# A change to a kernel

A Trainium2 kernel in raw Bass. Each change is traced through the code before it is run; then its result is given, and at the end why.

## The inputs

From the reference program:

~~~python
kernel_name = 'mk_adj_ffn_d1_adj_r2_0c1cb7'
~~~

The reference program's inputs, by name, type and shape:

~~~text
x: float32 [8192, 128]
adj: float32 [8192, 8192]
L0_gnn_W: float32 [128, 128]
L0_ffn_W_fx: float32 [512, 128]
L0_ffn_b_fx: float32 [512]
L0_ffn_W_x: float32 [512, 128]
L0_ffn_b_x: float32 [512]
L0_ffn_W_slice: float32 [64, 64]
L0_ffn_b_slice: float32 [64]
L0_ffn_temperature: float32 [1, 8, 1, 1]
L0_ffn_hy_in_w: float32 [1168, 512]
L0_ffn_hy_conv_w: float32 [640, 3]
L0_ffn_hy_conv_b: float32 [640]
L0_ffn_hy_dt_bias: float32 [8]
L0_ffn_hy_A_log: float32 [8]
L0_ffn_hy_D: float32 [8]
L0_ffn_hy_fcD_w: float32 [8, 512]
L0_ffn_hy_norm_w: float32 [512]
L0_ffn_hy_out_w: float32 [512, 512]
L0_ffn_out_w: float32 [128, 512]
L0_ffn_out_b: float32 [128]
~~~

## The kernel

This version passes the check below. Parts that the changes do not touch are left out, as marked.

~~~python
from collections import namedtuple
from contextlib import ExitStack, contextmanager
import concourse.bass as bass
from concourse import mybir
ALU = mybir.AluOpType
ACT = mybir.ActivationFunctionType
AX = mybir.AxisListType
F32 = mybir.dt.float32
F32R = mybir.dt.float32r
P = 128
D = 128
CH = 512
T4 = CH // P
RING = 4
H = 8
HD = 64
G = 64
HG = H * G
INNER = H * HD
NS = 64
CONV = INNER + 2 * NS
KW = 3
PROJ = 2 * INNER + 2 * NS + 2 * H
LN_EPS = 1e-5
EXP_MAX = 88.0
DECAY_MIN = -1.0e4
Chunk = namedtuple("Chunk", "n m J k last")
Seg = namedtuple("Seg", "rounds chunks")
class Steps:
    def __init__(self, sem, names):
        self.sem, self.names = sem, names.split()
    def value(self, name, rnd=0):
        return rnd * len(self.names) + self.names.index(name) + 1
def wait_step(eng, steps, name, rnd=0):
    eng.wait_ge(steps.sem, steps.value(name, rnd))
# ... lines 36 to 45 left out
def plan_first_reading(blocks):
    plan, n, m = [], 0, 0
    groups = blocks // RING
    for K in range(blocks):
# ... lines 50 to 58 left out
        segs, k = [], 0
        for part in parts:
            looped = len(parts) > 1 and part is parts[1]
            chunks = []
# ... lines 63 to 74 left out
def plan_second_reading(blocks, n, m):
    plan = []
    for I in reversed(range(blocks - 1)):
        a, b = divmod(I, RING)
        segs = []
        straight = RING - 1 - b
        if straight:
            segs.append(Seg(1, [Chunk(n + i, m + i, I + 1 + i, i, False) for i in range(straight)]))
# ... lines 83 to 88 left out
        for k in parts:
            if k:
                segs.append(Seg(k, [Chunk(n + i, m + i, RING * (a + 1 + done) + i, straight + RING * done + i if k == 1 else None, False)
                                    for i in range(RING)]))
                n, m, done = n + RING * k, m + RING * k, done + k
        plan.append((I, segs))
    return plan, n, m
def gnn_slice_ffn(nc, x, adj, gnn_W, W_fx, b_fx, W_x, b_x, W_slice, b_slice, temperature, in_w, conv_w,
                  conv_b, dt_bias, A_log, Dp, fcD_w, norm_w, hy_out_w, out_w, out_b, out):
    N = x.shape[0]
    BL = N // CH
    TILES = N // P
    first_plan, n1, m1 = plan_first_reading(BL)
    second_plan, n2, m2 = plan_second_reading(BL, n1, m1)
    contracted_at = {}
    for segs in first_plan:
        for seg in segs:
            for r in range(seg.rounds):
# ... lines 107 to 112 stand in the diff
    SLICE_ALONE = TILES - 6
    LATE = SLICE_ALONE - 3
    M0 = m1
    N0 = n1
    def sliced(m_base):
        i = m_base - M0
        k = i // 2
        return k if i > 0 and i % 2 == 1 and k < SLICE_ALONE else None
    with ExitStack() as ctx:
        def sb(name, shape, dt=F32):
            return ctx.enter_context(nc.sbuf_tensor(name, shape, dt))
        def psum(name, shape):
            return ctx.enter_context(nc.psum_tensor(name, shape, F32))
        def sem(name):
            return ctx.enter_context(nc.semaphore(name))
        turned = [psum(f"turned{i}", [P, 2 * CH]) for i in range(2)]
        acc = psum("acc", [P, CH])
        bank_a = psum("bank_a", [P, CH])
        bank_b = psum("bank_b", [P, CH])
        bank_c = psum("bank_c", [P, CH])
# ... lines 133 to 135 left out
        sup = sb("sup", [P, TILES, D])
# ... lines 137 to 143 left out
        lnx = sb("lnx", [P, T4, D])
        lnxT = sb("lnxT", [P, CH])
        logit = sb("logit", [P, 2, HG])
        expd = sb("expd", [P, 2, HG])
        sw = sb("sw", [P, 2, HG])
        w_raw = sw
        in_wT = sb("in_wT", [P, INNER // P, PROJ])
        hy_outT = sb("hy_outT", [P, INNER // P, INNER])
        W_fxT = sb("W_fxT", [P, INNER])
        out_wT = sb("out_wT", [P, INNER // P, D])
        fcD_T = sb("fcD_T", [P, INNER // P, H])
        gnn_WT = sb("gnn_WT", [P, D])
        W_logT = sb("W_logT", [P, HG])
        b_log = sb("b_log", [P, HG])
        ident = sb("ident", [P, P])
        ones = sb("ones", [P, 1])
        row_st = lnxT
        nat = lnx
# ... lines 162 to 166 left out
        mv = sb("mv", [P, T4, 2])
        sd = sb("sd", [P, T4])
        rstd4 = sb("rstd4", [P, T4])
# ... lines 170 to 175 stand in the diff
        mx = sb("mx", [P, H])
        neg_mx = sb("neg_mx", [P, 2, H])
        den = sb("den", [P, 2, H])
        rden = sb("rden", [P, 2, H])
        sw_sum = sb("sw_sum", [P, HG])
        temp = sb("temp", [P, H])
        rtemp = sb("rtemp", [P, H])
        bsl = sb("bsl", [P, G])
        out_bc = sb("out_bc", [P, 1])
        sw_dram = nc.dram_tensor("sw_dram", [N, HG], F32, kind="Internal").ap()
# ... lines 186 to 194 left out
        row_done = sem("row_done")
# ... lines 196 to 198 left out
        logits_in = sem("logits_in")
# ... lines 200 to 203 left out
        prep_v = Steps(sem("prep_v"), "stats aggr eps rstd norm")
        prep_a = Steps(sem("prep_a"), "sqrt")
        prep_t = Steps(sem("prep_t"), "support")
        deg_v = Steps(sem("deg_v"), "rows one inv scaled")
        deg_a = Steps(sem("deg_a"), "sqrt")
        fin_v = Steps(sem("fin_v"), "add relu x1 stats aggr eps")
        fin_t = Steps(sem("fin_t"), "turned")
# ... lines 211 to 216 left out
        sm_done = Steps(sem("sm_done"), "bias max neg")
# ... lines 218 to 220 left out
        sw_done = Steps(sem("sw_done"), "weights total")
# ... lines 222 to 224 left out
        set_v = Steps(sem("set_v"), "tmax tinv bx_wide wslT wlog blog_sum blog")
        set_t = Steps(sem("set_t"), "wslT wlog blog")
        units = [("in", in_w[r * P:min((r + 1) * P, PROJ), :], min(P, PROJ - r * P),
                  in_wT[:, :, r * P:min((r + 1) * P, PROJ)]) for r in range(-(-PROJ // P))]
        units += [("ho", hy_out_w[r * P:(r + 1) * P, :], P, hy_outT[:, :, r * P:(r + 1) * P])
                  for r in range(INNER // P)]
# ... lines 231 to 237 left out
        for K in range(BL):
            if K + 1 < BL:
                c_uses.append(("x", K + 1))
# ... lines 241 to 248 stand in the diff
        supf = sup[:, :, :].rearrange("p t d -> p (t d)")
        regions = [[ap, 0, size] for ap, size in (
            (supf, TILES * D), (logit[:, :, :].rearrange("p a g -> p (a g)"), 2 * HG),
            (expd[:, :, :].rearrange("p a g -> p (a g)"), 2 * HG))]
        def tmp(parts, *shape):
# ... lines 254 to 256 left out
            region = next(r for r in regions if r[1] + size <= r[2])
# ... lines 258 to 262 left out
        L = G
        KC = INNER // P
        TTs = tmp(P, HG)
        snorm = tmp(L, H)
        snorm_e = tmp(L, H)
        rsnorm = tmp(L, H)
        b_fx_w = sb("b_fx_w", [L, INNER])
        norm_ww = sb("norm_ww", [L, INNER])
        st_b = tmp(L, H, HD)
        st_s = st_b
        u_tok = tmp(L, INNER)
        uT = tmp(P, KC, L)
        z_tok = tmp(L, INNER)
        z_e = tmp(L, INNER)
        z_1 = z_e
        gate = tmp(L, INNER)
        CK = KC + 2
        cpad = tmp(P, CK, L + 2)
        cva = tmp(P, CK, L)
        cvb = tmp(P, CK, L)
        cvc = tmp(P, CK, L)
        cve = tmp(P, CK, L)
        xT = tmp(P, CK, L)
        conv_ws = sb("conv_ws", [P, CK, KW])
        conv_bs = sb("conv_bs", [P, CK])
        Cpad = tmp(NS, L + 2)
        x_tok = tmp(L, INNER)
        dtr = tmp(L, 2, H)
        dta = tmp(L, 2, H)
        dtb = tmp(L, 2, H)
        dtc = tmp(L, 2, H)
        dtd = tmp(L, 2, H)
        dtm = tmp(L, 2, H)
        dt = tmp(L, 2, H)
        dec = tmp(L, 2, H)
        decm = tmp(L, 2, H)
        dt_bw = sb("dt_bw", [L, H])
        a_lw = sb("a_lw", [L, H])
        a_cl = tmp(L, H)
        a_ex = tmp(L, H)
        Dw = sb("Dw", [L, H])
        seg_rhs = [tmp(L, H, L) for _ in range(2)]
        dec_e = [tmp(L, H, L) for _ in range(2)]
        cb = [tmp(L, L) for _ in range(2)]
        cbh = [tmp(L, H, L) for _ in range(2)]
        dmix = dec_e
        dsum = dec_e[0]
        fcd = tmp(L, H)
        xf = u_tok.rearrange("p (h c) -> p h c", h=H)
        y_s = z_tok
        yg = ygn = ygw = y_s
        ygs = sb("ygs", [L, 1])
        ygm = sb("ygm", [L, 1])
        ygq = sb("ygq", [L, 1])
        ygr = sb("ygr", [L, 1])
        ygT = tmp(P, KC, L)
# ... lines 319 to 331 stand in the diff
        y_out = [sem(f"y_out{i}") for i in range(2)]
        o_col = logit
        y_row = expd
# ... lines 335 to 341 left out
        fin_m = [m1] + [segs[-1].chunks[-1].m + RING * (segs[-1].rounds - 1) + 1 for _, segs in second_plan]
        fin_xt = [sum(1 for m in range(m1, fm + 1) if sliced(m) is not None) for fm in fin_m]
# ... lines 344 to 346 left out
        tiny = [
            (temp[:, :], wide(temperature.rearrange("a h b c -> (a h b c)"), P)),
            (b_xT[:, :], b_x.rearrange("(h c) -> c h", c=HD)),
            (bsl[:, :], wide(b_slice, P)),
# ... lines 351 to 353 left out
            (dt_bw[:, :], wide(dt_bias, L)),
            (a_lw[:, :], wide(A_log, L)),
            (Dw[:, :], wide(Dp, L)),
            (conv_ws[:, 0:KC, :], conv_w[0:INNER, :].rearrange("(k p) w -> p k w", p=P)),
            (conv_ws[0:NS, KC:CK, :], conv_w[INNER:CONV, :].rearrange("(k p) w -> p k w", p=NS)),
            (conv_bs[:, 0:KC], conv_b[0:INNER].rearrange("(k p) -> p k", p=P)),
            (conv_bs[0:NS, KC:CK], conv_b[INNER:CONV].rearrange("(k p) -> p k", p=NS)),
        ]
        TINY_FIRST = 3
# ... lines 363 to 365 left out
        def _(sp):
# ... lines 367 to 381 left out
            sp.dma_start(lnx[:, 1, :], gnn_W).then_inc(setup_in, 16)
            sp.dma_start(w_sl, W_slice).then_inc(setup_in, 16)
            sp.dma_start(w_x_c, W_x.rearrange("(h c) d -> c h d", c=HD)).then_inc(setup_in, 16)
            load_x(0)
            with nc.allow_non_contiguous_dma(reason="512 biases, turned"):
                for dst, src in tiny[:TINY_FIRST]:
                    sp.dma_start(dst, src).then_inc(logits_in, 16)
# ... lines 389 to 435 left out
        def _(pe):
            def turn(n, m, h, g=0):
# ... lines 438 to 441 left out
                for s in range(2):
                    for t in range(T4):
                        at = s * CH + t * P
                        col = (2 * h + s) * P
                        ins = pe.transpose(turned[h][:, at:at + P], a_ring[:, n % RING, t, col:col + P], ident[:, :])
                ins.then_inc(t_done, 1)
            def contract(m, h, first, last, g=0, stat_hi=None, stat_lo=None, into=acc):
                pe.wait_ge(lo_done, lin(2 * m + h + 1, 2 * RING, g))
                slot = 2 * (m % 2) + h
                sh = s_hi[:, m % 2] if stat_hi is None else stat_hi
                sl = s_lo[:, m % 2] if stat_lo is None else stat_lo
# ... lines 453 to 463 left out
            def chunk_sums(c, last, n_next, g=0):
                for h in range(2):
                    if n_next is not None:
# ... lines 467 to 474 stand in the diff
                    pe.wait_ge(c_copied, use)
                for t in range(T4):
                    ins = pe.transpose(bank_c[0:cols, t * P:t * P + k], src(t), ident[0:k, 0:k])
                ins.then_inc(c_filled, 1)
            def turn_x(K):
                wait_step(pe, prep_v, "norm", K)
                weights_turned(c_use(("x", K)), lambda t: lnx[:, t, :], P, P)
            def support(K):
# ... lines 483 to 485 left out
                bank = (bank_a, bank_b)[K % 2]
                for t in range(T4):
                    ins = pe.matmul(bank[:, t * D:(t + 1) * D], lnxT[:, t * P:(t + 1) * P], gnn_WT[:, :],
                                    start=True, stop=True)
                ins.then_inc(prep_t.sem, 1)
# ... lines 491 to 505 stand in the diff
                    k = units[u][2]
                    pe.wait_ge(w_landed[u % 2], 16 * (u // 2 + 1))
                    weights_turned(c_use(("w", u)), lambda t: w_raw[0:k, u % 2, t * P:(t + 1) * P], k, P)
            turn_x(0)
# ... lines 510 to 516 stand in the diff
                    with rounds(pe, seg.rounds) as g:
# ... lines 518 to 525 stand in the diff
                            if c.k == 1 and K < BL - 1:
                                support(K + 1)
                            if c.k in (1, 2):
                                turn_weights(K, c.k - 1)
            def finish(f):
# ... lines 531 to 533 left out
                else:
                    wait_step(pe, fin_v, "add", f - 1)
                    if fin_xt[f]:
                        pe.wait_ge(xtc_done, fin_xt[f])
                for t in range(T4):
                    ins = pe.transpose(bank_a[:, t * D:(t + 1) * D], row_st[:, t * P:(t + 1) * P], ident[:, :])
                ins.then_inc(fin_t.sem, 1)
            def slice_step(k, fins, g=0):
                R2 = RING // 2
                if 0 <= k < TILES:
                    pe.wait_ge(xa_done, lin(k + 1, R2, g))
                    wait_step(pe, fin_v, "add", fins - 1)
                    if k >= 1:
                        pe.wait_ge(xtc_done, lin(k, R2, g))
                    pe.transpose(bank_a[:, 0:P], xn_a[:, k % 2, :], ident[:, :]).then_inc(xt_done, 1)
                q = k - 1
                if 0 <= q < TILES:
# ... lines 551 to 553 left out
                    pe.matmul(bank_c[:, :], xnT[:, q % 2, :], W_logT[:, :], start=True, stop=True).then_inc(lg_done, 1)
                q = k - 5
                if 0 <= q < TILES:
                    pe.wait_ge(sw_done.sem, lin(sw_done.value("weights", q), 2 * R2, g))
                    pe.wait_ge(xb_done, lin(q + 1, R2, g))
                    pe.matmul(bank_b[:, :], xn_b[:, q % 2, :], sw[:, q % 2, :], start=(q == 0), stop=(q == TILES - 1),
# ... lines 560 to 567 stand in the diff
                            last = i == len(segs) - 1 and j == len(seg.chunks) - 1
                            chunk_sums(c, last, None if last and I == 0 else c.n + 1, g)
                            k = sliced(c.m)
                            if k is not None:
                                slice_step(k, fins, g)
                            if c.k == 0:
                                finish(fins)
                                fins += 1
            slice_step(SLICE_ALONE, fins)
            finish(fins)
            fins += 1
            for k in range(SLICE_ALONE + 1, SLICE_LAST + 1):
                slice_step(k, fins)
            def inc(ins):
                ins.then_inc(MIX_T.sem, 1)
            pe.wait_ge(tt_done, TILES)
            wait_step(pe, sw_done, "total", TILES - 1)
            for h in range(H):
                ins = pe.matmul(bank_a[0:G, h:h + 1], sw_sum[:, h * G:(h + 1) * G], ones[:, 0:1], start=True, stop=True)
            inc(ins)
            wait_step(pe, MIX_A, "TT")
            for h in range(H):
                ins = pe.matmul(bank_c[0:G, h * HD:(h + 1) * HD], TTs[:, h * G:(h + 1) * G],
                                W_fxT[:, h * HD:(h + 1) * HD], start=True, stop=True)
            inc(ins)
            wait_step(pe, MIX_V, "u")
            for c in range(KC):
# ... lines 595 to 600 stand in the diff
                                    uT[:, c, :], start=(c == 0), stop=(c == KC - 1))
            inc(ins)
            for k in range(2):
                for c in range(KC):
                    w0 = 2 * INNER + k * NS
# ... lines 606 to 629 stand in the diff
            inc(ins)
# ... lines 631 to 636 stand in the diff
                                start=True, stop=True)
            inc(ins)
            wait_step(pe, MIX_V, "ygw")
            for c in range(KC):
                ins = pe.transpose(bank_b[:, c * L:(c + 1) * L], ygw[:, c * P:(c + 1) * P], ident[0:L, 0:L])
            inc(ins)
            wait_step(pe, MIX_V, "ygTc")
            for k in range(KC):
                for c in range(KC):
                    ins = pe.matmul(bank_a[:, k * L:(k + 1) * L], hy_outT[:, c, k * P:(k + 1) * P], ygT[:, c, :],
                                    start=(c == 0), stop=(c == KC - 1))
            inc(ins)
            wait_step(pe, MIX_V, "bd1")
            for k in range(KC):
                ins = pe.matmul(bank_c[:, k * D:(k + 1) * D], bd[:, k, :], out_wT[:, k, :], start=True, stop=True)
            inc(ins)
            def back(r, g=0):
# ... lines 654 to 656 left out
                for t in range(T4):
                    ins = pe.transpose(bank_a[:, t * D:(t + 1) * D], o_col[:, r % 2, t * P:(t + 1) * P], ident[:, :])
# ... lines 659 to 668 left out
            wait_step(pe, MIX_V, "mlo")
# ... lines 670 to 678 left out
        def _(act):
            def high(m, h, g=0):
# ... lines 681 to 683 left out
                act.activation(hi[:, 2 * (m % 2) + h, :], turned[h][:, :], ACT.Copy).then_inc(hi_done, 1)
# ... lines 685 to 712 left out
            def save_sums(K):
                act.wait_ge(mm_done, 2 * (first_plan[K][-1].chunks[-1].m + 1))
                act.activation(rows[:, BL - 1 - K, :], acc[:, :], ACT.Copy).then_inc(row_done, 1)
# ... lines 716 to 746 left out
            def slice_step(k, g=0):
                R2 = RING // 2
                if 0 <= k < TILES:
# ... lines 750 to 752 left out
                    act.activation(xnT[:, k % 2, :], bank_a[:, 0:P], ACT.Copy).then_inc(xtc_done, 1)
                q = k - 2
                if 0 <= q < TILES:
# ... lines 756 to 758 left out
                    for h in range(H):
                        ins = act.activation(expd[:, q % 2, h * G:(h + 1) * G], logit[:, q % 2, h * G:(h + 1) * G],
                                             ACT.Exp, bias=neg_mx[:, q % 2, h:h + 1], accum_out=den[:, q % 2, h:h + 1])
                    ins.then_inc(exp_done, 1)
            for I, segs in second_plan:
                for seg in segs:
                    with rounds(act, seg.rounds) as g:
                        for c in seg.chunks:
# ... lines 767 to 769 left out
                            if c.m == M0:
                                save_sums(BL - 1)
                            k = sliced(c.m - 1)
                            if k is not None:
# ... lines 774 to 776 left out
            def inc(ins):
                ins.then_inc(MIX_A.sem, 1)
            act.wait_ge(tt_done, TILES)
# ... lines 780 to 798 stand in the diff
            inc(act.activation(ygq[:, :], ygm[:, :], ACT.Sqrt))
            wait_step(act, MIX_T, "M")
            inc(act.activation(m_hi[:, :], bank_c[:, :], ACT.Copy))
            def finish_columns(r, g=0):
# ... lines 803 to 805 left out
                act.activation(o_col[:, r % 2, :], (acc, bank_c)[r % 2][:, :], ACT.Identity, bias=out_bc[:, 0:1])\
# ... lines 807 to 820 left out
        def _(dve):
            def rest(m, h, g=0):
                dve.wait_ge(hi_done, lin(2 * m + h + 1, 2 * RING, g))
                slot = 2 * (m % 2) + h
                dve.tensor_tensor(lo[:, slot, :], turned[h][:, :], hi[:, slot, :], ALU.subtract).then_inc(lo_done, 1)
            def row_sums(c, g=0):
                dve.wait_ge(a_in[c.n % RING], lin(16 * (c.n // RING + 1), 16, g))
                dve.tensor_reduce(part[:, 2:T4, bass.ds(lin(c.J, RING, g), 1)],
                                  a_ring[:, c.n % RING, 2:T4, :], AX.X, ALU.add).then_inc(dve_sum, 1)
            def prepare(K):
# ... lines 831 to 839 left out
                dve.tensor_scalar(mv[:, :, 1], mv[:, :, 1], LN_EPS, None, ALU.add).then_inc(prep_v.sem, 1)
                wait_step(dve, prep_a, "sqrt", K)
                dve.reciprocal(rstd4[:, :], sd[:, :]).then_inc(prep_v.sem, 1)
                wait_step(dve, prep_v, "rstd", K)
                if K >= 1:
# ... lines 845 to 851 stand in the diff
                ins.then_inc(prep_v.sem, 1)
            def degrees(K):
                dve.wait_ge(act_sum, BL * (K + 1))
                dve.wait_ge(dve_sum, BL * (K + 1))
                dve.tensor_reduce(rsum[:, :], part[:, :, :], AX.X, ALU.add).then_inc(deg_v.sem, 1)
                wait_step(dve, deg_v, "rows", K)
                dve.tensor_scalar(rsum[:, :], rsum[:, :], 1.0, None, ALU.add).then_inc(deg_v.sem, 1)
                wait_step(dve, deg_a, "sqrt", K)
                dve.reciprocal(dcol[:, K * T4:(K + 1) * T4], rsq[:, :]).then_inc(deg_v.sem, 1)
                wait_step(dve, deg_v, "inv", K)
                wait_step(dve, prep_t, "support", K)
                bank = (bank_a, bank_b)[K % 2]
# ... lines 864 to 887 stand in the diff
                    prepare(K + 1)
                for seg in segs:
                    with rounds(dve, seg.rounds) as g:
                        for c in seg.chunks:
                            row_sums(c, g)
                            if c.last:
                                degrees(K)
# ... lines 895 to 900 stand in the diff
                    dve.tensor_copy(row_st[:, :], rows[:, f, :]).then_inc(fin_sums, 1)
                else:
                    dve.wait_ge(mm_done, 2 * fin_m[f])
                    dve.tensor_tensor(row_st[:, :], acc[:, :], rows[:, f, :], ALU.add).then_inc(fin_sums, 1)
            def finish_rows(f):
                I = BL - 1 - f
                wait_step(dve, fin_t, "turned", f)
                dve.tensor_tensor(nat[:, :, :], bank_a[:, :].rearrange("p (t d) -> p t d", t=T4),
                                  sup[:, I * T4:(I + 1) * T4, :], ALU.add).then_inc(fin_v.sem, 1)
                wait_step(dve, fin_v, "add", f)
                dve.scalar_tensor_tensor(out=nat[:, :, :], in0=nat[:, :, :], scalar=0.0,
                                         in1=dcol[:, I * T4:(I + 1) * T4].unsqueeze(2).to_broadcast([P, T4, D]),
                                         op0=ALU.max, op1=ALU.mult).then_inc(fin_v.sem, 1)
# ... lines 914 to 916 left out
                dve.tensor_tensor(x1[:, f * T4:(f + 1) * T4, :], nat[:, :, :], x_in[:, i % 2], ALU.add)\
                    .then_inc(fin_v.sem, 1)
            def finish_stats(f):
# ... lines 920 to 928 left out
                dve.tensor_scalar(mvx[:, f * T4:(f + 1) * T4, 1], mvx[:, f * T4:(f + 1) * T4, 1], LN_EPS, None, ALU.add)\
                    .then_inc(fin_v.sem, 1)
            def slice_logits(k, g=0):
                R2 = RING // 2
                q = k - 1
                if 0 <= q < TILES:
# ... lines 935 to 938 left out
                    dve.tensor_tensor(logit[:, q % 2, :], bank_c[:, :], b_log[:, :], ALU.add).then_inc(sm_done.sem, 1)
# ... lines 940 to 944 left out
                    dve.tensor_scalar(neg_mx[:, q % 2, :], mx[:, :], -1.0, None, ALU.mult).then_inc(sm_done.sem, 1)
            def slice_rows(k, g=0, count=1):
                R2 = RING // 2
                q = k + 1
                if 0 <= q < TILES:
# ... lines 950 to 953 left out
                    dve.tensor_scalar(xn_a[:, q % 2, :], x1[:, bass.ds(ti, 1), :].rearrange("p a d -> p (a d)"),
                                      mvx[:, bass.ds(ti, 1), 0], rstd[:, bass.ds(ti, 1)],
                                      ALU.subtract, ALU.mult).then_inc(xa_done, 1)
                q = k - 3
                if 0 <= q < TILES:
# ... lines 959 to 962 left out
                    dve.reciprocal(rden[:, q % 2, :], den[:, q % 2, :]).then_inc(rd_done, 1)
                    if q >= 2:
                        dve.wait_ge(tt_done, lin(q - 1, R2, g))
                    dve.tensor_scalar(xn_b[:, q % 2, :], x1[:, bass.ds(ti, 1), :].rearrange("p a d -> p (a d)"),
                                      mvx[:, bass.ds(ti, 1), 0], rstd[:, bass.ds(ti, 1)],
                                      ALU.subtract, ALU.mult).then_inc(xb_done, 1)
# ... lines 969 to 996 left out
            def V(name):
                wait_step(dve, MIX_V, name)
            def Aw(name):
                wait_step(dve, MIX_A, name)
            def Tw(name):
                wait_step(dve, MIX_T, name)
            order = iter(MIX_V.names)
            def inc(name, ins):
                assert next(order) == name, name
                ins.then_inc(MIX_V.sem, 1)
            def bc(ap, shape):
                return ap.unsqueeze(2).to_broadcast(shape)
            inc("gpad", dve.memset(cpad, 0.0))
            inc("C0", dve.memset(Cpad, 0.0))
            inc("C1", dve.memset(ygs[:, :], 0.0))
            dve.wait_ge(tiny_in, TINY)
            Tw("snorm")
            dve.tensor_scalar(a_cl, a_lw[:, :], EXP_MAX, None, ALU.min)
            inc("snorm", dve.tensor_copy(snorm, bank_a[0:L, 0:H]))
            V("snorm")
            inc("snorm_e", dve.tensor_scalar(snorm_e, snorm, 1e-5, None, ALU.add))
            V("snorm_e")
            inc("rsnorm", dve.reciprocal(rsnorm, snorm_e))
            inc("st_b", dve.tensor_tensor(st_b, b_fx_w[:, :].rearrange("p (h c) -> p h c", h=H),
                                          bc(snorm, [L, H, HD]), ALU.mult))
            V("st_b")
            Tw("st")
            inc("st_s", dve.tensor_tensor(st_s, bank_c[0:L, :].rearrange("p (h c) -> p h c", h=H), st_b, ALU.add))
            V("st_s")
# ... lines 1026 to 1031 stand in the diff
            inc("bpad", dve.tensor_copy(cpad[0:NS, KC:, 2:], acc[0:NS, 0:2 * L].rearrange("p (k l) -> p k l", k=2)))
            V("bpad")
            inc("c0", dve.tensor_tensor(cva, cpad[:, :, 0:L], bc(conv_ws[:, :, 0], [P, CK, L]), ALU.mult))
            inc("c1", dve.tensor_tensor(cvb, cpad[:, :, 1:L + 1], bc(conv_ws[:, :, 1], [P, CK, L]), ALU.mult))
            inc("c2", dve.tensor_tensor(cvc, cpad[:, :, 2:L + 2], bc(conv_ws[:, :, 2], [P, CK, L]), ALU.mult))
            V("c2")
            inc("c01", dve.tensor_tensor(cva, cva, cvb, ALU.add))
            V("c01")
# ... lines 1040 to 1052 stand in the diff
            inc("cr", dve.reciprocal(cve, cve))
            V("cr")
# ... lines 1055 to 1074 stand in the diff
            Tw("xtok")
            inc("xtok", dve.tensor_copy(x_tok, bank_b[0:L, :]))
            V("cb1")
            for i in range(2):
                inc(f"cbd{i}", dve.tensor_tensor(cbh[i], cb[i].unsqueeze(1).to_broadcast([L, H, L]),
                                                 bc(dt[:, i, :], [L, H, L]), ALU.mult))
            V("cbd1")
            for i in range(2):
                Aw(f"dec{i}")
# ... lines 1084 to 1094 stand in the diff
            inc("xf", dve.tensor_tensor(xf, x_tok.rearrange("p (h c) -> p h c", h=H), bc(fcd, [L, H, HD]), ALU.mult))
            V("xf")
# ... lines 1097 to 1102 stand in the diff
            V("ssq")
            inc("mean", dve.tensor_scalar(ygm[:, :], ygs[:, :], 1.0 / INNER, 1e-5, ALU.mult, ALU.add))
            Aw("sqrt")
            inc("rms", dve.reciprocal(ygr[:, :], ygq[:, :]))
            V("rms")
            inc("ygn", dve.tensor_scalar(ygn, yg, ygr[:, 0:1], None, ALU.mult))
            V("ygn")
            inc("ygw", dve.tensor_tensor(ygw, ygn, norm_ww[:, :], ALU.mult))
            Tw("ygT")
            inc("ygTc", dve.tensor_copy(ygT, bank_b[:, 0:KC * L].rearrange("p (k l) -> p k l", k=KC)))
            rest(m2, 0)
            rest(m2, 1)
            Tw("ot")
            wait_step(dve, MIX_P, "bdz")
            src = bank_a[:, 0:KC * L].rearrange("p (k l) -> p k l", k=KC)
            inc("bd0", dve.tensor_copy(bd[0:HD, :, 0:G], src[0:HD]))
            inc("bd1", dve.tensor_copy(bd[HD:P, :, G:2 * G], src[HD:P]))
            Aw("mhi")
            inc("mlo", dve.tensor_tensor(m_lo[:, :], bank_c[:, :], m_hi[:, :], ALU.subtract))
            def rows_out(r, g=0):
# ... lines 1123 to 1125 left out
                dve.tensor_tensor(y_row[:, r % 2, :].rearrange("p (t d) -> p t d", t=T4),
                                  bank_a[:, :].rearrange("p (t d) -> p t d", t=T4),
                                  x1[:, bass.ds(lin(r * T4, RING * T4, g), T4), :], ALU.add).then_inc(y_done, 1)
# ... lines 1129 to 1139 left out
            rows_out(BL - 2)
            rows_out(BL - 1)
        @block.gpsimd
# ... lines 1143 to 1148 stand in the diff
            pool.memset(more[:, :], 1.0)
            pool.memset(conv_ws[:, :, :], 0.0)
            pool.memset(conv_bs[:, :], 0.0).then_inc(ident_ok, 1)
            pool.wait_ge(ident_ok, 3)
            pool.affine_select(out=less[:, :], in_=less[:, :], compare_op=ALU.is_gt, fill=0.0, base=0,
                               pattern=[[1, L]], channel_multiplier=-1)
            pool.affine_select(out=more[:, :], in_=more[:, :], compare_op=ALU.is_gt, fill=0.0, base=0,
                               pattern=[[-1, L]], channel_multiplier=1)
            pool.affine_select(out=ident[:, :], in_=ident[:, :], compare_op=ALU.not_equal, fill=1.0, base=0,
                               pattern=[[-1, P]], channel_multiplier=1).then_inc(ident_ok, 1)
            with nc.allow_non_contiguous_dma(reason="a few hundred parameters"):
                for dst, src in tiny[TINY_FIRST:]:
# ... lines 1161 to 1165 left out
            def slice_step(k, g=0):
                R2 = RING // 2
                q = k - 3
                if 0 <= q < TILES:
# ... lines 1170 to 1177 left out
                    pool.tensor_tensor(s3, expd[:, q % 2, :].rearrange("p (h g) -> p h g", h=H),
                                       rden[:, q % 2, :].unsqueeze(2).to_broadcast([P, H, G]), ALU.mult)\
# ... lines 1180 to 1186 left out
                    pool.tensor_tensor(sw_sum[:, :], sw_sum[:, :], sw[:, q % 2, :], ALU.add).then_inc(sw_done.sem, 1)
            def roots(f):
                wait_step(pool, fin_v, "eps", f)
                pool.tensor_tensor(rstd[:, f * T4:(f + 1) * T4], mvx[:, f * T4:(f + 1) * T4, 1],
                                   half[:, :].to_broadcast([P, T4]), ALU.pow).then_inc(rstd_done, 1)
            for segs in first_plan:
                for seg in segs:
                    if any(c.m is not None for c in seg.chunks):
                        with rounds(pool, seg.rounds) as g:
                            for c in seg.chunks:
                                if c.m is not None:
                                    support_rest(c, g)
            for f, (I, segs) in enumerate(second_plan):
                for seg in segs:
# ... lines 1201 to 1216 stand in the diff
                    .then_inc(y_out[r % 2], 16)
            with rounds(pool, BL // RING) as g:
                for r in range(RING):
# ... lines 1220 to 1241 left out
~~~

## The check

Each version is built for the chip and then run in the instruction-level simulator with its race detector on. The run must end, and the outputs must be finite and agree with the reference within bounds. A version can fail by a data race, a semaphore race, a deadlock, NaN or inf, wrong values, a read of memory that it has not written, or a refusal by the build. The simulator fills memory that was never written with NaN and refuses most reads of bytes that still belong to an earlier tile.

## Change 1, to the kernel above

~~~diff
--- before.py
+++ after.py
@@ -107,6 +107,7 @@
                 contracted_at.update((c.n + RING * r, c.m + RING * r) for c in seg.chunks if c.m is not None)
     n_at = {m: n for n, m in contracted_at.items()}
     n_at[m1] = n1
+    first_blocks = [next(c.m for seg in segs for c in seg.chunks if c.k == 0) for segs in first_plan]
     second_blocks = [segs[0].chunks[0].m for _, segs in second_plan]
     assert n1 == BL * BL and n1 % RING == 0 and n2 % RING == 0 and m2 % 2 == 0
     SLICE_LAST = TILES + 4
@@ -170,6 +171,7 @@
         mvx = sb("mvx", [P, TILES, 2])
         rstd = sb("rstd", [P, TILES])
         half = sb("half", [P, 1])
+        minus_one = sb("minus_one", [P, 1])
         xns = sb("xns", [P, 6, D])
         xn_a, xn_b, xnT = xns[:, 0:2, :], xns[:, 2:4, :], xns[:, 4:6, :]
         junk = xns[:, 0:4, :].rearrange("p a d -> p (a d)").bitcast(mybir.dt.bfloat16)
@@ -241,8 +243,8 @@
             c_uses += [("w", u) for u in unit_block if unit_block[u] == K]
         def c_use(u):
             return c_uses.index(u)
-        w_sl = lnx[0:G, 0, 0:HD]
-        w_slT = lnx[0:HD, 2, 0:G]
+        w_sl = xns[0:G, 4, 0:HD]
+        w_slT = xns[0:HD, 5, 0:G]
         w_x_c = expd[0:HD, :, :].rearrange("c a (h d) -> c (a h) d", d=D)
         b_xT = sb("b_xT", [HD, H])
         b_x_wide = logit[0:HD, :, :].rearrange("c a (h d) -> c (a h) d", d=P)
@@ -319,13 +321,13 @@
         bd = lnxT[:, :].rearrange("p (k d) -> p k d", k=KC)
         less = sb("less", [L, L])
         more = sb("more", [L, L])
-        MIX_V = Steps(sem("mix_v"), "gpad C0 C1 snorm snorm_e rsnorm st_b st_s u uTc xpad bpad c0 c1 c2 c01 c012 cb "
-                      "dt_add dt_neg dt_abs ce1 cr xT Cp dt_one dt_max dt dtm decm "
-                      "rhs0 rhs1 cb0 cb1 xtok cbd0 cbd1 mix0 mix1 dsum zc zr gate fcd xf y yg ssq mean rms "
+        MIX_V = Steps(sem("mix_v"), "gpad C0 C1 snorm snorm_e rsnorm st_b st_s u uTc dt_add dt_neg dt_abs dt_one dt_max dt dtm decm "
+                      "rhs0 rhs1 xpad bpad c0 c1 c2 c01 c012 cb ce1 cr xT Cp "
+                      "cb0 cb1 xtok cbd0 cbd1 mix0 mix1 dsum fcd xf y yg ssq mean rms "
                       "ygn ygw ygTc bd0 bd1 mlo")
-        MIX_A = Steps(sem("mix_a"), "TT aexp cexp dexp dln u_z zexp dec0 dec1 sqrt mhi")
-        MIX_T = Steps(sem("mix_t"), "snorm st uT xbc bc dt z cb xtok seg0 seg1 fcd y ygT ot M")
-        MIX_P = Steps(sem("mix_p"), "bdz")
+        MIX_A = Steps(sem("mix_a"), "TT aexp dexp dln dec0 dec1 cexp u_z zexp sqrt mhi")
+        MIX_T = Steps(sem("mix_t"), "snorm st uT dt xbc bc seg0 seg1 z cb xtok fcd y ygT ot M")
+        MIX_P = Steps(sem("mix_p"), "bdz plus power gate")
         ot_done = sem("ot_done")
         nat_done = sem("nat_done")
         y_done = sem("y_done")
@@ -467,8 +469,12 @@
                         turn(n_next, c.m + 1, h, g)
                     if h == 0:
                         pe.wait_ge(sl_done, lin(c.m + 1, RING, g))
-                        if c.k == 0 and c.m >= M0:
+                        if c.k == 0 and c.m in first_blocks[1:]:
+                            pe.wait_ge(row_done, first_blocks.index(c.m))
+                        if c.k == 0 and c.m in second_blocks:
                             pe.wait_ge(fin_sums, second_blocks.index(c.m) + 1)
+                        if c.m == M0:
+                            pe.wait_ge(row_done, BL)
                     contract(c.m, h, c.k == 0, last, g)
             def weights_turned(use, src, k, cols):
                 if use >= 1:
@@ -491,15 +497,6 @@
             pe.wait_ge(ident_ok, 4)
             pe.wait_ge(setup_in, 48)
             pe.transpose(bank_c[:, 0:P], lnx[:, 1, :], ident[:, :]).then_inc(c_filled, 1)
-            pe.transpose(bank_a[0:HD, 0:G], w_sl, ident[0:G, 0:G]).then_inc(set_t.sem, 1)
-            wait_step(pe, set_v, "wslT")
-            for h in range(H):
-                ins = pe.matmul(bank_a[:, h * G:(h + 1) * G], w_x_c[:, h, :], w_slT, start=True, stop=True)
-            ins.then_inc(set_t.sem, 1)
-            for h in range(H):
-                ins = pe.matmul(bank_b[:, h * G:(h + 1) * G], b_x_wide[:, h, :], w_slT, start=True, stop=True)
-            ins.then_inc(set_t.sem, 1)
-            wait_step(pe, set_v, "blog")
             def turn_weights(K, i):
                 u = PER * (K - FIRST_UNITS) + i
                 if 0 <= u and u in unit_block and unit_block[u] == K:
@@ -510,7 +507,16 @@
             support(0)
             turn_x(1)
             support(1)
-            for h in range(2):
+            pe.transpose(acc[0:HD, 0:G], w_sl, ident[0:G, 0:G]).then_inc(set_t.sem, 1)
+            wait_step(pe, set_v, "wslT")
+            for h in range(H):
+                ins = pe.matmul(turned[0][:, h * G:(h + 1) * G], w_x_c[:, h, :], w_slT, start=True, stop=True)
+            ins.then_inc(set_t.sem, 1)
+            for h in range(H):
+                ins = pe.matmul(turned[1][:, h * G:(h + 1) * G], b_x_wide[:, h, :], w_slT, start=True, stop=True)
+            ins.then_inc(set_t.sem, 1)
+            for h, name in enumerate(("wlog", "blog_sum")):
+                wait_step(pe, set_v, name)
                 turn(n_at[0], 0, h)
             for K, segs in enumerate(first_plan):
                 for seg in segs:
@@ -518,8 +524,6 @@
                         for c in seg.chunks:
                             if c.m is None:
                                 continue
-                            if c.k == 0 and K >= 1:
-                                pe.wait_ge(row_done, K)
                             chunk_sums(c, c.last, n_at[c.m + 1], g)
                             if c.k == 0 and 1 <= K < BL - 1:
                                 turn_x(K + 1)
@@ -560,8 +564,6 @@
                               skip_group_check=True).then_inc(tt_done, 1)
             fins = 0
             for I, segs in second_plan:
-                if fins == 0:
-                    pe.wait_ge(row_done, BL)
                 for i, seg in enumerate(segs):
                     with rounds(pe, seg.rounds) as g:
                         for j, c in enumerate(seg.chunks):
@@ -595,6 +597,10 @@
                 ins = pe.transpose(bank_b[:, c * L:(c + 1) * L], u_tok[:, c * P:(c + 1) * P], ident[0:L, 0:L])
             inc(ins)
             wait_step(pe, MIX_V, "uTc")
+            for c in range(KC):
+                ins = pe.matmul(bank_a[0:L, 0:2 * H], uT[:, c, :], in_wT[:, c, PROJ - 2 * H:PROJ],
+                                start=(c == 0), stop=(c == KC - 1))
+            inc(ins)
             for k in range(KC):
                 for c in range(KC):
                     ins = pe.matmul(bank_b[:, k * L:(k + 1) * L], in_wT[:, c, INNER + k * P:INNER + (k + 1) * P],
@@ -606,24 +612,20 @@
                     ins = pe.matmul(acc[0:NS, k * L:(k + 1) * L], in_wT[:, c, w0:w0 + NS],
                                     uT[:, c, :], start=(c == 0), stop=(c == KC - 1))
             inc(ins)
-            for c in range(KC):
-                ins = pe.matmul(bank_a[0:L, 0:2 * H], uT[:, c, :], in_wT[:, c, PROJ - 2 * H:PROJ],
-                                start=(c == 0), stop=(c == KC - 1))
-            inc(ins)
-            for c in range(KC):
-                ins = pe.matmul(bank_c[0:L, :], uT[:, c, :], in_wT[:, c, 0:INNER], start=(c == 0), stop=(c == KC - 1))
-            inc(ins)
-            wait_step(pe, MIX_V, "Cp")
-            for i, at in ((0, 0), (1, 2)):
-                ins = pe.matmul(acc[0:L, i * L:(i + 1) * L], xT[0:NS, KC, :], Cpad[:, at:at + L], start=True, stop=True)
-            inc(ins)
-            for c in range(KC):
-                ins = pe.transpose(bank_b[0:L, c * P:(c + 1) * P], xT[:, c, :], ident[:, :])
-            inc(ins)
             for i, (w, name) in enumerate(((more, "rhs0"), (less, "rhs1"))):
                 wait_step(pe, MIX_V, name)
                 inc(pe.matmul(turned[i][0:L, 0:H * L], w[:, :], seg_rhs[i].rearrange("p a b -> p (a b)"),
                               start=True, stop=True))
+            for c in range(KC):
+                ins = pe.matmul(bank_c[0:L, :], uT[:, c, :], in_wT[:, c, 0:INNER], start=(c == 0), stop=(c == KC - 1))
+            inc(ins)
+            wait_step(pe, MIX_V, "Cp")
+            for i, at in ((0, 0), (1, 2)):
+                ins = pe.matmul(acc[0:L, i * L:(i + 1) * L], xT[0:NS, KC, :], Cpad[:, at:at + L], start=True, stop=True)
+            inc(ins)
+            for c in range(KC):
+                ins = pe.transpose(bank_b[0:L, c * P:(c + 1) * P], xT[:, c, :], ident[:, :])
+            inc(ins)
             wait_step(pe, MIX_V, "dt_add")
             for c in range(KC):
                 ins = pe.matmul(bank_a[0:L, 0:H], xT[:, c, :], fcD_T[:, c, :], start=(c == 0), stop=(c == KC - 1))
@@ -631,6 +633,7 @@
             wait_step(pe, MIX_A, "dec1")
             for h in range(2):
                 turn(n2, m2, h)
+            wait_step(pe, MIX_A, "u_z")
             wait_step(pe, MIX_V, "dsum")
             for h in range(H):
                 ins = pe.matmul(bank_c[0:L, h * HD:(h + 1) * HD], dsum[:, h, :], x_tok[:, h * HD:(h + 1) * HD],
@@ -780,19 +783,19 @@
             inc(act.activation(TTs, bank_b[:, :], ACT.Copy))
             wait_step(act, MIX_V, "snorm")
             inc(act.activation(a_ex, a_cl, ACT.Exp))
-            wait_step(act, MIX_V, "cb")
-            inc(act.activation(cve, cvb, ACT.Exp, scale=-1.0))
             wait_step(act, MIX_V, "dt_abs")
             inc(act.activation(dtc, dtb, ACT.Exp))
             wait_step(act, MIX_V, "dt_one")
             inc(act.activation(dtd, dtm, ACT.Ln))
+            for i in range(2):
+                wait_step(act, MIX_T, f"seg{i}")
+                inc(act.activation(dec_e[i], turned[i][0:L, 0:H * L].rearrange("p (h l) -> p h l", h=H), ACT.Exp))
+            wait_step(act, MIX_V, "cb")
+            inc(act.activation(cve, cvb, ACT.Exp, scale=-1.0))
             wait_step(act, MIX_T, "z")
             inc(act.activation(z_tok, bank_c[0:L, :], ACT.Copy))
             wait_step(act, MIX_A, "u_z")
             inc(act.activation(z_e, z_tok, ACT.Exp, scale=-1.0))
-            for i in range(2):
-                wait_step(act, MIX_T, f"seg{i}")
-                inc(act.activation(dec_e[i], turned[i][0:L, 0:H * L].rearrange("p (h l) -> p h l", h=H), ACT.Exp))
             for h in range(2):
                 high(m2, h)
             wait_step(act, MIX_V, "mean")
@@ -845,7 +848,6 @@
                     dve.wait_ge(c_filled, c_use(("x", K - 1)) + 1)
                 else:
                     dve.wait_ge(c_filled, 1)
-                    wait_step(dve, set_t, "wslT")
                 for t in range(T4):
                     ins = dve.tensor_scalar(lnx[:, t, :], x_in[:, K % 2, t, :], mv[:, t, 0:1], rstd4[:, t:t + 1],
                                             ALU.subtract, ALU.mult)
@@ -864,24 +866,25 @@
                 dve.tensor_tensor(sup[:, K * T4:(K + 1) * T4, :], bank[:, :].rearrange("p (t d) -> p t d", t=T4),
                                   dcol[:, K * T4:(K + 1) * T4].unsqueeze(2).to_broadcast([P, T4, D]),
                                   ALU.mult).then_inc(deg_v.sem, 1)
-            dve.wait_ge(logits_in, 16 * TINY_FIRST)
-            dve.tensor_scalar(temp[:, :], temp[:, :], 1e-6, None, ALU.max).then_inc(set_v.sem, 1)
-            wait_step(dve, set_v, "tmax")
-            dve.reciprocal(rtemp[:, :], temp[:, :]).then_inc(set_v.sem, 1)
-            dve.tensor_copy(b_x_wide, b_xT[:, :].unsqueeze(2).to_broadcast([HD, H, P])).then_inc(set_v.sem, 1)
-            wait_step(dve, set_t, "wslT")
-            dve.tensor_copy(w_slT, bank_a[0:HD, 0:G]).then_inc(set_v.sem, 1)
-            rt = rtemp[:, :].unsqueeze(2).to_broadcast([P, H, G])
-            wait_step(dve, set_t, "wlog")
-            wait_step(dve, set_v, "tinv")
-            dve.tensor_tensor(W_logT[:, :].rearrange("p (h g) -> p h g", h=H),
-                              bank_a[:, :].rearrange("p (h g) -> p h g", h=H), rt, ALU.mult).then_inc(set_v.sem, 1)
-            wait_step(dve, set_t, "blog")
-            bl = b_log[:, :].rearrange("p (h g) -> p h g", h=H)
-            dve.tensor_tensor(bl, bank_b[:, :].rearrange("p (h g) -> p h g", h=H),
-                              bsl[:, :].unsqueeze(1).to_broadcast([P, H, G]), ALU.add).then_inc(set_v.sem, 1)
-            wait_step(dve, set_v, "blog_sum")
-            dve.tensor_tensor(bl, bl, rt, ALU.mult).then_inc(set_v.sem, 1)
+            def logits_setup():
+                dve.wait_ge(logits_in, 16 * TINY_FIRST)
+                dve.tensor_scalar(temp[:, :], temp[:, :], 1e-6, None, ALU.max).then_inc(set_v.sem, 1)
+                wait_step(dve, set_v, "tmax")
+                dve.reciprocal(rtemp[:, :], temp[:, :]).then_inc(set_v.sem, 1)
+                dve.tensor_copy(b_x_wide, b_xT[:, :].unsqueeze(2).to_broadcast([HD, H, P])).then_inc(set_v.sem, 1)
+                wait_step(dve, set_t, "wslT")
+                dve.tensor_copy(w_slT, acc[0:HD, 0:G]).then_inc(set_v.sem, 1)
+                rt = rtemp[:, :].unsqueeze(2).to_broadcast([P, H, G])
+                wait_step(dve, set_t, "wlog")
+                wait_step(dve, set_v, "tinv")
+                dve.tensor_tensor(W_logT[:, :].rearrange("p (h g) -> p h g", h=H),
+                                  turned[0][:, 0:HG].rearrange("p (h g) -> p h g", h=H), rt, ALU.mult).then_inc(set_v.sem, 1)
+                wait_step(dve, set_t, "blog")
+                bl = b_log[:, :].rearrange("p (h g) -> p h g", h=H)
+                dve.tensor_tensor(bl, turned[1][:, 0:HG].rearrange("p (h g) -> p h g", h=H),
+                                  bsl[:, :].unsqueeze(1).to_broadcast([P, H, G]), ALU.add).then_inc(set_v.sem, 1)
+                wait_step(dve, set_v, "blog_sum")
+                dve.tensor_tensor(bl, bl, rt, ALU.mult).then_inc(set_v.sem, 1)
             prepare(0)
             for K, segs in enumerate(first_plan):
                 if K + 1 < BL:
@@ -895,6 +898,8 @@
                             if c.m is not None:
                                 rest(c.m, 0, g)
                                 rest(c.m, 1, g)
+                    if K == 0 and seg is segs[0]:
+                        logits_setup()
             def finish_sums(f):
                 if f == 0:
                     dve.wait_ge(row_done, BL)
@@ -1026,6 +1031,27 @@
             inc("u", dve.tensor_tensor(u_tok.rearrange("p (h c) -> p h c", h=H), st_s, bc(rsnorm, [L, H, HD]), ALU.mult))
             Tw("uT")
             inc("uTc", dve.tensor_copy(uT, bank_b[:, 0:KC * L].rearrange("p (k l) -> p k l", k=KC)))
+            Tw("dt")
+            inc("dt_add", dve.tensor_tensor(dtr, bank_a[0:L, 0:2 * H].rearrange("p (a h) -> p a h", a=2),
+                                            dt_bw[:, :].unsqueeze(1).to_broadcast([L, 2, H]), ALU.add))
+            V("dt_add")
+            inc("dt_neg", dve.tensor_scalar(dta, dtr, -1.0, None, ALU.mult))
+            V("dt_neg")
+            inc("dt_abs", dve.tensor_tensor(dtb, dtr, dta, ALU.min))
+            Aw("dexp")
+            inc("dt_one", dve.tensor_scalar(dtm, dtc, 1.0, None, ALU.add))
+            inc("dt_max", dve.tensor_scalar(dtr, dtr, 0.0, None, ALU.max))
+            Aw("dln")
+            V("dt_max")
+            inc("dt", dve.tensor_tensor(dt, dtr, dtd, ALU.add))
+            V("dt")
+            inc("dtm", dve.tensor_tensor(dec, dt, a_ex.unsqueeze(1).to_broadcast([L, 2, H]), ALU.mult))
+            V("dtm")
+            inc("decm", dve.tensor_scalar(decm, dec, -1.0, DECAY_MIN, ALU.mult, ALU.max))
+            V("decm")
+            for i, w in enumerate((less, more)):
+                inc(f"rhs{i}", dve.tensor_tensor(seg_rhs[i], w[:, :].unsqueeze(1).to_broadcast([L, H, L]),
+                                                 bc(decm[:, i, :], [L, H, L]), ALU.mult))
             Tw("xbc")
             inc("xpad", dve.tensor_copy(cpad[:, 0:KC, 2:], bank_b[:, 0:KC * L].rearrange("p (k l) -> p k l", k=KC)))
             Tw("bc")
@@ -1040,13 +1066,6 @@
             inc("c012", dve.tensor_tensor(cva, cva, cvc, ALU.add))
             V("c012")
             inc("cb", dve.tensor_tensor(cvb, cva, bc(conv_bs[:, :], [P, CK, L]), ALU.add))
-            Tw("dt")
-            inc("dt_add", dve.tensor_tensor(dtr, bank_a[0:L, 0:2 * H].rearrange("p (a h) -> p a h", a=2),
-                                            dt_bw[:, :].unsqueeze(1).to_broadcast([L, 2, H]), ALU.add))
-            V("dt_add")
-            inc("dt_neg", dve.tensor_scalar(dta, dtr, -1.0, None, ALU.mult))
-            V("dt_neg")
-            inc("dt_abs", dve.tensor_tensor(dtb, dtr, dta, ALU.min))
             Aw("cexp")
             inc("ce1", dve.tensor_scalar(cve, cve, 1.0, None, ALU.add))
             V("ce1")
@@ -1055,20 +1074,6 @@
             inc("xT", dve.tensor_tensor(xT, cvb, cve, ALU.mult))
             V("xT")
             inc("Cp", dve.tensor_copy(Cpad[:, 1:L + 1], xT[0:NS, KC + 1, :]))
-            Aw("dexp")
-            inc("dt_one", dve.tensor_scalar(dtm, dtc, 1.0, None, ALU.add))
-            inc("dt_max", dve.tensor_scalar(dtr, dtr, 0.0, None, ALU.max))
-            Aw("dln")
-            V("dt_max")
-            inc("dt", dve.tensor_tensor(dt, dtr, dtd, ALU.add))
-            V("dt")
-            inc("dtm", dve.tensor_tensor(dec, dt, a_ex.unsqueeze(1).to_broadcast([L, 2, H]), ALU.mult))
-            V("dtm")
-            inc("decm", dve.tensor_scalar(decm, dec, -1.0, DECAY_MIN, ALU.mult, ALU.max))
-            V("decm")
-            for i, w in enumerate((less, more)):
-                inc(f"rhs{i}", dve.tensor_tensor(seg_rhs[i], w[:, :].unsqueeze(1).to_broadcast([L, H, L]),
-                                                 bc(decm[:, i, :], [L, H, L]), ALU.mult))
             Tw("cb")
             inc("cb0", dve.tensor_tensor(cb[0], acc[0:L, 0:L], less[:, :], ALU.mult))
             inc("cb1", dve.tensor_tensor(cb[1], acc[0:L, L:2 * L], more[:, :], ALU.mult))
@@ -1084,11 +1089,6 @@
                 inc(f"mix{i}", dve.tensor_tensor(dmix[i], dec_e[i], cbh[i], ALU.mult))
             V("mix1")
             inc("dsum", dve.tensor_tensor(dsum, dmix[0], dmix[1], ALU.add))
-            inc("zc", dve.tensor_scalar(z_1, z_e, 1.0, None, ALU.add))
-            V("zc")
-            inc("zr", dve.reciprocal(z_1, z_1))
-            V("zr")
-            inc("gate", dve.tensor_tensor(gate, z_tok, z_1, ALU.mult))
             Tw("fcd")
             inc("fcd", dve.tensor_tensor(fcd, bank_a[0:L, 0:H], Dw[:, :], ALU.add))
             V("fcd")
@@ -1097,6 +1097,7 @@
             Tw("y")
             inc("y", dve.tensor_tensor(y_s, bank_c[0:L, :], xf.rearrange("p h c -> p (h c)"), ALU.add))
             V("y")
+            wait_step(dve, MIX_P, "gate")
             inc("yg", dve.tensor_tensor(yg, y_s, gate, ALU.mult))
             V("yg")
             inc("ssq", dve.tensor_tensor_reduce(z_e, yg, yg, 1.0, 0.0, ALU.mult, ALU.add, ygs[:, :]))
@@ -1143,6 +1144,7 @@
         def _(pool):
             pool.memset(ident[:, :], 0.0).then_inc(ident_ok, 1)
             pool.memset(ones[:, :], 1.0)
+            pool.memset(minus_one[:, :], -1.0)
             pool.memset(half[:, :], -0.5).then_inc(ident_ok, 1)
             pool.memset(sw_sum[:, :], 0.0)
             pool.memset(less[:, :], 1.0)
@@ -1201,16 +1203,22 @@
                     with rounds(pool, seg.rounds) as g:
                         for c in seg.chunks:
                             support_rest(c, g)
-                            if c.k == min(f, 2):
-                                roots(f)
                             k = sliced(c.m - 3)
                             if k is not None:
                                 slice_step(k, g)
+                            if c.k == min(f, 2):
+                                roots(f)
             slice_step(SLICE_ALONE)
             roots(BL - 1)
             for k in range(SLICE_ALONE + 1, SLICE_LAST + 1):
                 slice_step(k)
             pool.memset(bd, 0.0).then_inc(MIX_P.sem, 1)
+            wait_step(pool, MIX_A, "zexp")
+            pool.tensor_tensor(z_1, z_e, ones[0:L, :].to_broadcast([L, INNER]), ALU.add).then_inc(MIX_P.sem, 1)
+            wait_step(pool, MIX_P, "plus")
+            pool.tensor_tensor(z_1, z_1, minus_one[0:L, :].to_broadcast([L, INNER]), ALU.pow).then_inc(MIX_P.sem, 1)
+            wait_step(pool, MIX_P, "power")
+            pool.tensor_tensor(gate, z_tok, z_1, ALU.mult).then_inc(MIX_P.sem, 1)
             def store_y(r, g=0):
                 pool.wait_ge(y_done, lin(r + 1, RING, g))
                 pool.dma_start(out_rows[g * -RING + (BL - 1 - r)], y_row[:, r % 2, :].rearrange("p (t d) -> p t d", t=T4))\
~~~

### Trace

**Step 1. Hunks in order.**
- `first_blocks`: first `m` of each first-reading block.
- `minus_one` `[P, 1]`: 4 bytes per partition.
- `w_sl`, `w_slT` move from `lnx` to `xns` rows 4 and 5.
- `MIX_V`, `MIX_A`, `MIX_T`, `MIX_P` are renamed and reordered. zc, zr and gate leave DVE; plus, power and gate join Pool.
- `chunk_sums`: the `row_done` waits move behind the first turn.
- PE setup: logit weights move after `support(1)`, in `acc`, `turned[0]`, `turned[1]`.
- The outer `row_done` waits go, in both readings.
- PE tail: dt first, seg before z, cb and xtok; `u_z` wait before y.
- ACT tail: dec0 and dec1 come before cexp, u_z and zexp.
- DVE: `prepare` loses its `wslT` wait; `logits_setup()` runs after the first segment of K=0; the dt chain moves up; the gate chain leaves; a wait on `MIX_P` gate is added after y.
- Pool: a memset, `roots` after `slice_step`, three gate instructions.

**Step 2. Setup buffers.** Does anything overwrite `xns` rows 4 and 5 early? `junk` is `xns[:, 0:4, :]`, and `xn_a`, `xn_b` are rows 0 to 3. Rows 4 and 5 are `xnT`, first written by ACT in the second reading. `w_sl` is loaded under `setup_in`, and PE waits for 48, three DMAs of 16. `prepare(0)` overwrites `lnx`, whose remaining setup reader is the `gnn_W` transpose; `dve.wait_ge(c_filled, 1)` covers it.

**Step 3. Setup PSUM.** Four banks in `turned`, plus `acc`, `bank_a`, `bank_b`, `bank_c`, make eight. Each new matmul group writes 512 columns, the first bank of its `turned` tensor. DVE reads `turned[0]` at "wlog" (5) and `turned[1]` at "blog_sum" (6). PE waits for 5 before turning h=0 and 6 before h=1. The `acc` transpose is read at "wslT" (4), which PE awaits, and that value also covers `bx_wide` (3). The wait on "blog" (7) is gone. Who orders the last `b_log` write before `slice_logits`? It is a DVE write, and DVE later waits on its own increments, such as `prep_v` "rstd" of later blocks. The VectorE queue is strict FIFO, so this ordering is plausible and `b_log` raises no finding.

**Step 4. Can `logits_setup` deadlock?** DVE stops at "wslT" until PE passes `support(1)`. That needs `prepare(1)`, issued before the segment loop, and ACT copies in omitted lines. K=0 contracts only its last chunk, which must not lie in `segs[0]`. The segment split is also omitted. Pool's test `any(c.m is not None ...)` shows that read-only segments are expected. Nothing printed shows a cycle, so the question remains open but unsupported.

**Step 5. Row waits.** For K=1, PE now turns the next chunk, then waits `row_done >= 1`, then contracts with start. For K=BL-1 the value is BL-1. At `c.m == M0` it waits for BL. The turn writes `turned`, while `save_sums` reads `acc`; each overwrite of `acc` is still behind its wait. `save_sums(BL-1)` needs only the `mm_done` of contractions already issued, so no cycle appears.

**Step 6. Pool `roots` after `slice_step`.** Second-reading block f has f+1 chunks, starting at offset f(f+1)/2. Roots for f≥2 sits at offset f(f+1)/2+2; Pool step k sits at 2k+4. They coincide at f=3 (offset 8, k=2) and f=4 (offset 12, k=4). Step 2 has q=-1 and does nothing there. Step 4 has q=1 and needs DVE `slice_rows(4)`, which normalises tile 5 of block 1, whose roots are long done. Block f's roots are first read at k=4f-1; for f=14 that is Pool offset 114 against roots at 107. The swap makes no cycle.

**Step 7. Tail step lists.** DVE increments run uTc, dt_add, dt_neg, dt_abs, dt_one, dt_max, dt, dtm, decm, rhs0, rhs1, xpad, ..., Cp, cb0, matching the names, so the `inc` assertion holds. PE: uT, dt, xbc, bc, seg0, seg1, z, cb, xtok, fcd, y matches. ACT: aexp, dexp, dln, dec0, dec1, cexp, u_z, zexp, sqrt matches. Pool: bdz, plus, power, gate matches.

**Step 8. Tail PSUM.** dt in `bank_a` follows DVE's snorm read; fcd waits for dt_add. z writes `bank_c` after uTc, so after st_s. cb writes `acc` after Cp, so after bpad. The y matmuls overwrite `bank_c`, which ACT reads at u_z; `wait_step(pe, MIX_A, "u_z")` closes it. `turned` is reused after dec1.

**Step 9. Pool gate operands.** `pow` and broadcast operands already occur in `roots`. All three instructions use SBUF, so the PSUM prohibition is respected. `minus_one` is set before the `half` memset that increments `ident_ok`, and Pool waits on that. `z_e` is written at zexp, which Pool awaits, and each following step has its wait. The later `ssq` write of `z_e` comes after the gate wait.

**Step 10. Who still reads `z_tok` when y is written?** The aliases say `y_s = z_tok`. The DVE lines are:
`Tw("y")`, `inc("y", dve.tensor_tensor(y_s, bank_c[0:L, :], ...))`, `V("y")`, `wait_step(dve, MIX_P, "gate")`.
Thus y overwrites `z_tok` before the gate wait. Pool reads the same bytes in `pool.tensor_tensor(gate, z_tok, z_1, ALU.mult)`. Could `Tw("y")` imply the gate? PE's y waits on dec1, u_z and dsum. None depends on `MIX_P`. The fcd and xf steps depend on xT and x_tok, with no Pool result either. So the write and Pool's read are unordered.

Formerly DVE itself computed gate before y, and its own later waits, such as `V("xf")`, ordered the read. That protection left with the moved block.

**Step 11. Second reader of the same bytes.** ACT's `z_e` exponential also reads `z_tok`. Formerly `Aw("dec1")` implied zexp, because decays came later on ACT. Now dec0 and dec1 precede it, and PE waits only for u_z, the step before zexp. DVE's `Aw("cexp")` is earlier as well. Hence y is unordered with zexp too. The Trainium skill's overview states that engines run in parallel and synchronise only by semaphores, so program position on separate engines gives nothing.

**Step 12. Weighing.** The missing orders on `z_tok` are present on every schedule and visible in printed lines. If y lands before Pool multiplies, gate also takes wrong values, but the detector should object to the overlap itself. The setup deadlock possibility rests on omitted lines and ranks lower. The forecast is a data race between DVE's y write and the Pool or ACT reads of `z_tok`.

Verdict before the run: it fails with a data race (chance of passing: 4 in 100).

### Result

The version failed with a data race.

~~~text
RaceCondition: Single-core race (core 0)
WRITE(sup) without proper synchronization with prior op READ(sup) which is Activation instruction #1947, but this WRITE is only synchronized with Activation instructions through #1946.
Prior Instruction I-16256 : ACT Activation wait:S[mix_a]>=8 out=[dt.float32@sup_set+2328:[[8192, 64], [1, 512]]] in=[dt.float32@sup_set+1816:[[8192, 64], [1, 512]], 0, -1, 0] func=ActivationFunctionType.Exp  update:S[mix_a]++1
Current Instruction I-20475 : DVE TensorTensor wait:S[mix_t]>=13 out=[dt.float32@sup_set+1816:[[8192, 64], [1, 512]]] in=[dt.float32@bank_c_set:[[512, 64], [1, 512]], dt.float32@sup_set+1048:[[8192, 64], [1, 512]]] op=AluOpType.add  update:S[mix_v]++1
~~~

## Trying a fix

Step 11 found the reported pair: ACT's zexp, signalled at `mix_a` 8 and reading `z_tok` at `sup_set+1816`, against DVE's y write there. Step 10's Pool read is equally unordered. One gate wait before y must cover both, since gate follows zexp through plus and power.

~~~diff
--- before.py
+++ after.py
@@ -1096,7 +1096,7 @@
             V("xf")
             Tw("y")
+            wait_step(dve, MIX_P, "gate")
             inc("y", dve.tensor_tensor(y_s, bank_c[0:L, :], xf.rearrange("p h c -> p (h c)"), ALU.add))
             V("y")
-            wait_step(dve, MIX_P, "gate")
             inc("yg", dve.tensor_tensor(yg, y_s, gate, ALU.mult))
             V("yg")
~~~

The gate increment follows Pool's read of `z_tok`, and Pool waits for zexp, so both readers precede y. The same wait still precedes yg, which reads gate. No step on the path to gate needs y, so no cycle arises, and no count or allocation changes. The remaining risk is a fault later in the tail, or wrong values from Pool's power, that the early stop hid. Chance of passing: 88 in 100.

The patched version passed the check.

The run confirms that the gate wait before `y` closes both reads of `z_tok`; it was not run on a chip. The patch cures the fault and gives up only the overlap of `y` with `zexp` and Pool's chain. In the try, "signalled at `mix_a` 8" is false: `zexp` waits for 8 (`u_z`) and signals 9.

## Why change 1 failed

Engines run in parallel and are ordered only by semaphores: the rule comes from the code and the Trainium skill's overview. Before the change, `zexp` preceded `dec1` on ACT, so `Aw("dec1")` covered it, and `gate` ran on DVE and was covered by `V("fcd")`.

A chip has no order there either. If `y` lands before Pool's multiply, the gate is wrong. How often that would happen was not run.

The trace in hindsight. Steps 10 and 11 decided it, and both hold. Step 11 names the reported pair; the Pool read of step 10 was not reported.

Step 3's close on `b_log` holds by its first reason, that DVE later waits on its own later increments, as `V("fcd")` covered `gate` before the change. Its second reason gives nothing by itself: FIFO queue order does not show that the earlier write is complete when the later instruction starts.

Step 4's "K=0 contracts only its last chunk" rests on left-out lines.

Step 6 takes f=14 without working out N. The message also supplies it: the row of 8192 elements in `sup` is `TILES * D`, so `TILES` is 64, `BL` is 16 and f=14 is the last block of the second reading. The figures of the step recount: k=55 gives Pool offset 2·55+4=114, and the roots sit at 105+2=107. The DVE positions of `slice_rows` are left out. Its coincidences at f=3 and f=4 are only the first; f=7 (offset 30, k=13) is another.

The patched version keeps all these lines, so the check found no hang or race in them.

To carry over. When a chain is moved to another engine, or the steps of an engine are reordered, list every reader of each aliased buffer (here `y_s = z_tok`). Check that the overwriting instruction is ordered after every reader, by a wait of its own or through a chain of waits (for a reader on its own engine an explicit drain serves too); a wait for an earlier step of a reader's engine is not enough.
